# A change to a kernel

A Trainium2 kernel in raw Bass. Each change is traced through the code before it is run; then its result is given, and at the end why.

## The inputs

From the reference program:

~~~python
kernel_name = 'mk_conv_preact_d2_conv_nchw192_r2_4ca40f'
~~~

The reference program's inputs, by name, type and shape:

~~~text
x: float32 [4, 96, 128, 128]
L0_conv_ln_w: float32 [96]
L0_conv_ln_b: float32 [96]
L0_conv_q_w: float32 [96, 96]
L0_conv_q_dw: float32 [96, 1, 3, 3]
L0_conv_kv_w: float32 [48, 96]
L0_conv_kv_dw: float32 [48, 1, 3, 3]
L0_conv_proj_w: float32 [96, 96]
L0_conv_temperature: float32 [8, 1, 1]
L1_conv_w1: float32 [96, 96, 1, 1]
L1_conv_w3: float32 [96, 96, 3, 3]
L1_conv_w5: float32 [96, 96, 5, 5]
L1_conv_wd: float32 [96, 96, 3, 3]
L1_conv_wf: float32 [96, 384, 1, 1]
~~~

## The kernel

This version passes the check below. Parts that the changes do not touch are left out, as marked.

~~~python
from contextlib import ExitStack
import concourse.bass as bass
from concourse import mybir
def build_program(nc, x, ln_w, ln_b, q_w, q_dw, kv_w, kv_dw, proj_w, temperature, w1, w3, w5, wd, wf, out):
    f32, f16, bf16, i32 = mybir.dt.float32, mybir.dt.float16, mybir.dt.bfloat16, mybir.dt.int32
    ALU = mybir.AluOpType
    ACT = mybir.ActivationFunctionType
    AX = mybir.AxisListType
    B, C, H, W = x.shape
    P = 128
    HEADS, GROUPS = 8, 32
    CG = C // GROUPS
    KV = kv_w.shape[0]
    KC = KV // 2
    HD = C // HEADS
    CO = C + KV
    QK = C + KC
    EPS = 1e-5
    BANK = 512
    AR = BANK // W
    AT = H // AR
    AD = 4
    NP = CO + C
    DC = 6
# ... lines 25 to 37 left out
    OR = 3
    BPU = 4
    UR = OR * BPU
    UNITS = -(-H // UR)
    LASTB = -(-(H - (UNITS - 1) * UR) // OR)
    LASTR = H - (UNITS - 1) * UR
    PARTS_OF_T = ((0, 1), (1, 2), (3, 3))
    HC = W // 2
    PC = HC + 2
    RW = 2 * PC
    NPT = 5
    PLAIN = NPT * RW
# ... lines 50 to 55 left out
    SLOTS = 2 * (BPU + 1)
    KIND_TAPS = (2, 3, 3)
    KIND_AT = (0, 2, 5)
    PLANE_AT = (None, 0, PC)
    POINTS = (4, 3, 1, 0, 2)
# ... lines 61 to 67 stand in the diff
    with ctx:
        def sb(name, shape, dt=f32):
            return ctx.enter_context(nc.sbuf_tensor(name, shape, dt))
        START = 12
        counted = []
        def sem(name):
            counted.append(ctx.enter_context(nc.semaphore(name)))
            return counted[-1]
        def plain_sem(name):
            return ctx.enter_context(nc.semaphore(name))
        X = sb("X", [C, H * W])
# ... lines 79 to 82 left out
        GROUPS_QK = QK // GC
        Q_AT = SLOT
        WORK_AT = Q_AT + WORK
        Q = region[:, Q_AT:WORK_AT].rearrange("p (c h) -> p c h", c=CO)
        work = region[:, WORK_AT:26478]
        HL = region[:, 0:GROUPS_QK * SLOT].bitcast(f16).rearrange("p (g h e) -> p g h e", g=GROUPS_QK, h=H)
        W16 = sb("W16", [P, (2 * 8 * NRT + NLOW) * C], f16)
        taps16 = lambda k: W16[:, k * 8 * NRT * C:(k + 1) * 8 * NRT * C].rearrange("p (r x c) -> p r x c", r=NRT, x=8)
        wh = taps16(0)
        wl = taps16(1)
        wp = W16[:, 2 * 8 * NRT * C:].rearrange("p (n c) -> p n c", c=C)
        W32 = W16[0:C].bitcast(f32)
        FOLDED_AT = (2 * 8 * NRT + NLOW) * C // 2 - 5 * 5 * C
        folded = W32[:, FOLDED_AT:].rearrange("p (y n) -> p y n", y=5)
        proj = sb("proj", [C, NP])
        V = sb("V", [P, 3, 3 * CO])
# ... lines 99 to 102 left out
        cbias = sb("cbias", [P, CO])
        small = sb("small", [P, 48])
        nsums = sb("nsums", [C, 2 * AT])
        epsc = sb("epsc", [P, 2])
# ... lines 107 to 112 stand in the diff
        vr, sd, rr = (work[:, a:a + AD * AR].rearrange("p (i r) -> p i r", i=AD) for a in (2432, 2448, 2464))
        stage = [work[0:C, j * BANK:(j + 1) * BANK] for j in range(3)]
        stats = work[0:C, 6180:6180 + AT * 6].rearrange("p (t s) -> p t s", s=6)
        junk = region[0:C, 0:2 * BANK].bitcast(bf16)
        T = work[:, 1536:1536 + 2 * DM * BW].rearrange("p (i m x) -> p i m x", i=2, m=DM)
# ... lines 118 to 127 left out
        S = [work[:, a:a + VR * QK // 2].bitcast(f16).rearrange("p (r c) -> p r c", r=VR) for a in (0, 1024, 1984, 2944)]
        strip_at = lambda k: S[0] if k == 0 else S[1 + (k - 1) % 3]
        assert len(vs) == KEPT and GROUPS_QK * SLOT + 3 * VR * VP <= Q_AT + QK * H
        VBANK = (1, 2, 1, 2, 4, 5, 6, 7)
# ... lines 132 to 134 left out
        hi, hi2, lo = (ring(k) for k in range(3))
# ... lines 136 to 139 left out
        ACC_AT = Y2_AT + YR * RW
        OB_AT = ACC_AT + 3 * UR * HC
# ... lines 142 to 144 left out
        acc = f32at(ACC_AT, 3 * UR * HC).rearrange("p (i c n) -> p i c n", i=OR, c=3)
# ... lines 146 to 148 left out
        def buffers(u):
# ... lines 150 to 156 left out
            else:
                whole = f32at(OB_AT if u == 1 else cs_at, nb * NPT * PC).rearrange("p (k e) -> p k e", k=nb)
# ... lines 159 to 185 left out
        LNW, LNB, TEMP, MEAN, VAR, MG, DEV, VG, RSTD, SA, SBI, AMAX, POW, WSC, OSC, DIAG, RN, NMX, DEN, RDEN, RES0 = range(21)
        GMAX = 25
        SUM, SQ, SHIFT, SPARE, MEAN2, NSH = 31, 32, 33, 34, 35, 36
        OSC_MHALF, OSC_MSIXTH, OSC_SIXTH, OSC_THIRD, OSC_THIRDS, OSC_HALF = range(37, 43)
# ... lines 190 to 258 left out
        NPLACES = 14
        s_cv = sem("convolved_point")
        s_t1 = sem("first_point_copied")
        s_acc = sem("output_steps")
# ... lines 263 to 269 stand in the diff
        NLOADS = 13
# ... lines 271 to 277 stand in the diff
        SUMMED = (6, 7, 8)
        TAKEN = [m for m in range(LS) if m not in SUMMED]
        N_KEPT, N_MEANN, N_VGN, N_AFFN = 1, 4, 10, 12
        N_DIAG, N_RNK, N_NMX, N_ATT, N_MBLK = (N_AFFN + k for k in (3, 6, 11, 13, 14))
# ... lines 282 to 294 left out
        def place_groups(queue, signal, dst, low, at, m, k, part):
            x, z, end = PARTS[part]
            last = z - x
            queue.dma_start(dst[64:96, :, x:z - 2], low[64:96, :, x + 2:z]).then_inc(signal, 16)
            queue.dma_start(lo[64:96, at:at + m, z:end], low[64:96, k:k + m, z:end]).then_inc(signal, 16)
            queue.dma_start(lo[96:P, at:at + m, z:end - 1], low[64:96, k:k + m, z + 1:end]).then_inc(signal, 16)
        def place_first(queue, b, part, tiles=True, groups=True):
# ... lines 302 to 304 left out
            queue.wait_ge(s_l, b * UNITS * NL + 2 * part + 2 + START)
            if tiles:
                queue.dma_start(hi[C:P, 0:5, x:end], low[0:32, :, x:end]).then_inc(signal, 16)
                queue.dma_start(hi2[C:P, 0:5, x:end], low[32:64, :, x:end]).then_inc(signal, 16)
                queue.dma_start(lo[0:32, 0:5, x:end], low[64:96, :, x:end]).then_inc(s_firstlo[part], 16)
                queue.dma_start(lo[32:64, 0:5, x:end - 1], low[64:96, :, x + 1:end]).then_inc(s_firstlo[part], 16)
            if groups:
                place_groups(queue, s_firstlo[part], lo[:, 0:5], low, 0, BPU, 1, part)
        def copy_block(queue, i):
            at, to = 5 * i + BPU, 5 * (1 - i)
            for t, rows, x, end in ((hi, slice(0, P), 0, BLK), (hi2, slice(0, P), 0, BLK),
                                    (lo, slice(0, 64), 0, PART - 1), (lo, slice(0, 64), PART, BLK - 1),
                                    (lo, slice(64, 96), 0, 2 * RW - 2), (lo, slice(64, 96), PART, PART + 3 * RW - 2)):
                queue.dma_start(t[rows, to, x:end], t[rows, at, x:end]).then_inc(s_dup[i], 16)
        @block.sync
        def _(sync):
# ... lines 321 to 333 left out
            for dst, src in loads:
                sync.dma_start(dst, src).then_inc(s_w, 16)
# ... lines 336 to 345 left out
            def place_weights():
                sync.wait_ge(s_split, N_SPLIT)
# ... lines 348 to 352 left out
                for ck in (1, 2):
                    at = NPT + NRT * (ck - 1)
                    for q in range(3):
                        places.append((wp[32 * q:32 * q + 32, at:at + NRT, :], wh[64:C, :, KIND_AT[ck] + q, :]))
                for dst, src in places:
                    sync.dma_start(dst, src).then_inc(s_wt, 16)
                assert len(places) == NPLACES
            def place_low(b, u):
# ... lines 361 to 364 left out
                sync.wait_ge(s_l, (b * UNITS + u + 1) * NL + START)
                sync.dma_start(flat(hi[C:P, a:e]), flat(low[0:32])).then_inc(s_ext[i], 16)
                sync.dma_start(flat(hi2[C:P, a:e]), flat(low[32:64])).then_inc(s_ext[i], 16)
                sync.dma_start(flat(lo[0:32, a:e]), flat(low[64:96])).then_inc(s_extlo[i], 16)
                sync.dma_start(flat(lo[32:64, a:e])[:, 0:nb * BLK - 1], flat(low[64:96])[:, 1:nb * BLK]).then_inc(s_extlo[i], 16)
                for part in range(2):
                    place_groups(sync, s_extlo[i], lo[:, a:e], low, 5 * i, nb, 0, part)
            def place_second(b):
# ... lines 373 to 380 left out
                def lows_of(part, signal):
                    x, end = PARTS[part][0], PARTS[part][2]
                    sync.dma_start(lo[0:32, a:e, x:end], low[64:96, :, x:end]).then_inc(signal, 16)
                    sync.dma_start(lo[32:64, a:e, x:end - 1], low[64:96, :, x + 1:end]).then_inc(signal, 16)
                sync.wait_ge(s_l, (b * UNITS + 1) * NL + 2 + START)
# ... lines 386 to 388 left out
                sync.wait_ge(s_l, (b * UNITS + 2) * NL + START)
# ... lines 390 to 393 left out
            def write_out(b, u):
                r = LASTR if u == UNITS - 1 else UR
                rows = slice(u * UR, u * UR + r)
                if u == UNITS - 1:
                    sync.wait_ge(s_acc, (b + 1) * UNITS * NACC + START)
                else:
                    sync.wait_ge(s_res, b * (UNITS - 1) + u + 1 + START)
                sync.dma_start(out[b:b + 1, :, rows, :].rearrange("o c h w -> (o c) (h w)"), ob[:, 0:r * W]).then_inc(s_out, 16)
# ... lines 402 to 405 left out
            for b in range(B):
# ... lines 407 to 414 left out
                sync.wait_ge(s_h, (b * UNITS + 1) * NH + START)
                sync.wait_ge(s_cv, b * UNITS * NCV + START)
# ... lines 417 to 427 left out
        def _(pool):
# ... lines 429 to 466 left out
            for j in range(3):
                if j == 2:
                    pool.wait_ge(s_st, N_AFF + START)
                for d in range(3):
                    at = RES0 + (d + j - 1) % 3
                    turn = small[:, at:at + 1]
                    product = turned if d else V[:, j, :]
# ... lines 474 to 481 left out
            def split_weights():
                split = Steps(s_split)
                def step(ins):
                    split.done(ins)
                    pool.wait_ge(s_split, split.value())
                pool.wait_ge(s_fold, N_COPIES + 6 + 5)
                h = [folded[:, y].rearrange("p (x c) -> p x c", x=5) for y in range(5)]
                early, late = (W32[:, at:at + 5 * C].rearrange("p (x c) -> p x c", x=5)
                               for at in ((NRT - 2) * 4 * C, (2 * NRT - 2) * 4 * C))
                fast_at = lambda rt: (NRT - 4) * 4 * C if rt < 5 else (NRT - 2) * 4 * C if rt < 7 else FOLDED_AT + (24 if rt == 8 else 21) * C // 2
                def add(wrow, a, b_):
                    step(pool.tensor_tensor(wrow, a, b_, ALU.add))
                    return wrow
                def take(wrow, a, b_):
                    step(pool.tensor_tensor(wrow, a, b_, ALU.subtract))
                    return wrow
                def columns(rt, row):
                    pairs = row[:, 0:4].rearrange("p (k x) c -> p k x c", x=2)
                    odd, even = pairs[:, :, 1], pairs[:, :, 0]
                    at = fast_at(rt)
                    fast = W32[:, at:at + 8 * C].rearrange("p (x c) -> p x c", x=8)
                    step(pool.tensor_copy(fast[:, 0:2], odd))
                    step(pool.tensor_copy(fast[:, 2:8:5], row[:, 0:5:4]))
                    step(pool.tensor_tensor(fast[:, 3:5], row[:, 2:5:2], odd, ALU.subtract))
                    step(pool.tensor_tensor(fast[:, 5:7], even, odd, ALU.subtract))
                    step(pool.tensor_copy(wh[0:C, rt], fast))
# ... lines 508 to 514 stand in the diff
                columns(1, add(early, early, h[0]))
                add(early, h[0], h[2])
                columns(3, take(early, early, h[1]))
                add(early, h[0], h[2])
                columns(4, add(early, early, h[1]))
                columns(5, h[3])
                add(late, h[4], h[4])
                columns(6, add(late, late, h[3]))
                take(late, h[3], h[4])
                add(h[4], h[3], h[4])
                columns(7, late)
                columns(8, h[4])
                step(pool.memset(wp.rearrange("p n c -> p (n c)"), 0.0))
                assert split.n == N_SPLIT
            for b in range(B):
# ... lines 530 to 541 left out
                def first_planes():
                    _, _, pln, yb, cs = buffers(0)
                    rows = X[:, 0:(4 * OR + OR) * W].rearrange("p (r j c) -> p r c j", j=HC, c=2)
# ... lines 545 to 572 left out
                def residual(u, r):
                    pool.wait_ge(s_acc, (b * UNITS + u + 1) * NACC + START)
                    pool.tensor_tensor(ob[:, 0:r * W], ob[:, 0:r * W], X[:, bass.ds(u * UR * W, r * W)], ALU.add).then_inc(s_res, 1)
                def differences(u, whole, half):
                    n = b * UNITS + u
                    nb, _, pln, y2, _ = buffers(whole)
                    at = lambda r: y2[:, r:r + OR * (nb - 1) + 1:OR]
                    if half == 0:
                        pool.wait_ge(s_h, (n - 1) * NH + 4 + START)
                        pool.wait_ge(s_l, n * NL + START)
# ... lines 583 to 592 left out
                pool.wait_ge(s_pl, (later(b, UNITS - 2) - 1) * NPL + 6 + START)
# ... lines 594 to 601 left out
        def _(pe):
            setup = Steps(s_pt)
            mm, tr = nc.tensor.matmul, nc.tensor.transpose
# ... lines 605 to 607 left out
            for k in range(3):
                mm(ps[:, 5 + k, 0:3 * CO], onesr, dwrow[:, 3 * CO * k:3 * CO * (k + 1)], start=True, stop=True).then_inc(s_spread, 1)
# ... lines 610 to 616 left out
            for t in range(TAPS):
# ... lines 618 to 629 left out
                for m, (w, br) in enumerate(terms):
                    last = mm(ps[0:C, (4 + t // 5) % 8, t % 5 * C:(t % 5 + 1) * C], w, wfT[:, br, :],
# ... lines 632 to 634 left out
                if t == 4:
                    pe.wait_ge(s_dv, N_BOUND)
                    setup.done(mm(ps[0:C, 2, 0:CO], center, wTs, start=True, stop=True))
                    setup.done(mm(ps[:, 3, 0:CO], lnbb, wT, start=True, stop=True))
                    setup.done(mm(ps[:, 3, CO:CO + 1], ones, col(WMAX), start=True, stop=True))
            def keep_warm(bank, count):
                for _ in range(count):
                    mm(ps[:, bank, 0:P], ident[:], ident[:], start=True, stop=True)
            def group_mean(st, moment, ready, bank):
                pe.wait_ge(s_st, ready + START)
                st.done(mm(ps[0:C, bank, 0:1], gmean[:], col(moment), start=True, stop=True))
# ... lines 646 to 653 left out
            setup.done(mm(ps[0:C, 2, 0:5], ones[:, 0:C], tsums[:, 6:11], start=True, stop=True))
            keep_warm(0, 6)
            assert st.n == N_PPRE
            for b in range(B):
                st = Steps(s_pst, N_PPRE + b * NPST)
                sv = N_PRE + b * NST
                if b < 1:
                    pe.wait_ge(s_dv, N_AMAX - 1)
# ... lines 662 to 668 stand in the diff
                            last = mm(ps[:, 2 * i + r // 2, r % 2 * 256:r % 2 * 256 + NP], y1[:, i, r * W:(r + 1) * W],
                                      proj[:], start=True, stop=True)
                        last.then_inc(s_pa, 1)
                pe.wait_ge(s_pq, b * AT + AT - AD + 1 + START)
                keep_warm(0, 16)
                def depthwise(k2, lows):
                    for i in range(2):
# ... lines 676 to 681 left out
                        for c in range(DC):
# ... lines 683 to 686 left out
                            src = Q[:, bass.ds((k2 * 2 + i) * DC + c, 1), :].rearrange("p o h -> p (o h)")
                            mm(o, T[:, i, 3 * c + 1, 0:W], src, start=True, stop=False)
                            mm(o[:, 1:H], T[:, i, 3 * c, 0:W], src[:, 0:H - 1], start=False, stop=False)
                            last = mm(o[:, 0:H - 1], T[:, i, 3 * c + 2, 0:W], src[:, 1:H], start=False, stop=True)
                        last.then_inc(s_dw, 1)
# ... lines 692 to 696 left out
                def turned_values(first, count):
                    for k in range(first, first + count):
# ... lines 699 to 702 left out
                        for j in range(VR // 4):
                            last = tr(ps[:, VBANK[k], j * P:(j + 1) * P],
                                      vs[k % KEPT][:, 4 * j:4 * j + 4, :].rearrange("p r c -> p (r c)"), ident[:])
                        last.then_inc(s_vt, 1)
                def gram(k):
                    pe.wait_ge(s_S, b * VPAIRS + k + 1 + START)
                    for r in range(VR):
                        last = mm(ps[0:QK, 0, 0:2 * QK].rearrange("p (g e) -> p g e", g=GROUPS_QK),
                                  strip_at(k)[:, r, :], HL[:, :, k * VR + r, :],
                                  start=k == 0 and r == 0, stop=True, skip_group_check=True)
                    last.then_inc(s_g, 1)
# ... lines 714 to 724 left out
                st.done(mm(ps[0:C, 3, 0:KC], att[C:QK, 2 * P:2 * P + C], ident[C:QK, C:QK], start=True, stop=True))
                turned_values(EARLY + 1, 2)
                pe.wait_ge(s_st, sv + N_RNK + START)
                st.done(mm(ps[0:C, 0, 0:KC], att[C:QK, P:P + C], att[C:QK, P + C:P + QK], start=True, stop=True))
                turned_values(EARLY + 3, 2)
                pe.wait_ge(s_st, sv + N_ATT + START)
                st.done(mm(ps[:, 3, 0:C], att[0:C, 3 * P:4 * P], pT[:], start=True, stop=True))
# ... lines 732 to 734 left out
                for k in range(SETS):
                    if k == 1:
                        pe.wait_ge(s_vc, (b + 1) * VPAIRS + START)
                    for j in range(AR):
                        if k >= 2 and j % 2 == 0:
                            pe.wait_ge(s_x1, (b * SETS + k - 2) * 2 + j // 2 + 1 + START)
                        mm(ps[0:C, 4 * (k % 2) + j, :], mblk[VP * j:VP * (j + 1), :],
                           vT[VP * j:VP * (j + 1), k * BANK:(k + 1) * BANK], start=True, stop=True).then_inc(s_o, 1)
                pe.wait_ge(s_x1, (b * SETS + SETS - 1) * 2 + START)
                keep_warm(0, 4)
                group_mean(st, MEAN2, sv + N_MEAN2, 7)
# ... lines 746 to 756 stand in the diff
                                pe.wait_ge(s_h, n * NH + 4 + START)
                                pe.wait_ge(s_firstp[0], (b + 1) * FIRSTP + START)
                            else:
                                pe.wait_ge(s_dup[1 - i], (b * 5 + k2 + i) * DUP + START)
                                if halves:
                                    pe.wait_ge(s_h, n * NH + 4 + START)
                                    pe.wait_ge(s_sec, (b + 1) * SECP + START)
# ... lines 764 to 780 stand in the diff
                        if halves and g == 2:
# ... lines 782 to 789 stand in the diff
                            rts = [(p, 0)] + ([(SECOND[p], 1)] if p in SECOND else [])
                            steps = []
                            for rt, second in rts:
                                for x_ in range(KIND_TAPS[ck]):
                                    steps.append((wh[:, rt, KIND_AT[ck] + x_, :], window(hi, P, second, x_)))
# ... lines 795 to 802 stand in the diff
                            if split and ck == 0:
                                if first:
                                    pe.wait_ge(s_firstlo[g // 2], (b + 1) * FIRSTLO + START)
                                elif halves and g == 0:
                                    pe.wait_ge(s_seclo, (b + 1) * SECLO + START)
                                else:
                                    pe.wait_ge(s_extlo[i], (b * 5 + k2 + i) * EXTLO + START)
                                for at_, w, src in late:
                                    mm(at_, w, src, start=False, stop=True, skip_group_check=True)
                            for k, (w, src) in enumerate(steps):
# ... lines 813 to 826 stand in the diff
            act.wait_ge(s_pool0, NPOOL)
            for k in range(3):
                act.wait_ge(s_spread, k + 1)
                act.activation(rawdw.rearrange("p m d -> p (m d)")[:, 3 * CO * k:3 * CO * (k + 1)], ps[:, 5 + k, 0:3 * CO],
# ... lines 831 to 859 left out
            def deviation(products, bank, scaled=0):
                act.wait_ge(s_pst, products + START)
# ... lines 862 to 866 left out
            for b in range(B):
                sv = N_PRE + b * NST
                act.wait_ge(s_st, sv + START)
                act.wait_ge(s_l, b * UNITS * NL + START)
# ... lines 871 to 912 left out
                def next_sums(c, j, loads, first=False):
# ... lines 914 to 918 left out
                    if first:
                        total.then_inc(s_nsh, 1)
                        act.wait_ge(s_nsh, b * 2 + 1 + START)
                        act.activation(col(NSH), nsums[:, 0:1], ACT.Copy, scale=-1.0 / BANK).then_inc(s_nsh, 1)
# ... lines 923 to 947 left out
                def values_out(first, count):
                    for k in range(first, first + count):
                        act.wait_ge(s_vt, b * VPAIRS + k + 1 + START)
                        act.activation(vT[:, k * BANK:(k + 1) * BANK], ps[:, VBANK[k], :], ACT.Copy).then_inc(s_vc, 1)
# ... lines 952 to 969 left out
                def squared(k, half, parts, n):
                    width = 4 * BANK // parts
                    act.wait_ge(s_xs, b * (SETS + 2) + n + START)
                    act.activation(junk[:, 0:width], X[:, bass.ds(k * 4 * BANK + half * width, width)], ACT.Square,
# ... lines 974 to 983 left out
                one = buffers(0)[2][:, 1:5, 4 * RW:5 * RW].rearrange("p k (c j) -> p k c j", c=2)[:, :, :, 1:1 + HC]
# ... lines 985 to 988 left out
                def rows_normed(u, whole):
                    y2 = buffers(whole)[3]
                    r = YR if whole < UNITS - 1 else LASTR - 1
                    act.activation(y2[:, 0:r].rearrange("p r (c j) -> p r c j", c=2)[:, :, :, 1:1 + HC],
                                   X[:, bass.ds((u * UR + 1) * W, r * W)].rearrange("p (r j c) -> p r c j", j=HC, c=2),
                                   ACT.Identity, bias=col(SBI), scale=col(SA)).then_inc(s_y2, 1)
                def highs(u, i, whole, midway):
                    n = b * UNITS + u
                    nb, _, pln, _, cs = buffers(whole)
                    a, e = new_slots(whole, i)
                    def copied(part, done):
                        x, z, end = PARTS[part]
                        act.wait_ge(s_h, n * NH + done + START)
                        act.activation(hi2[0:C, a:e, x:z], hi[0:C, a:e, x:z], ACT.Copy).then_inc(s_h, 1)
                        act.activation(hi2[0:C, a:e, z:end], hi[0:C, a:e, z:end], ACT.Copy).then_inc(s_h, 1)
                    def plain(dst, part):
                        x, z, end = PARTS[part]
                        src = pln[:, :, 3 * RW:PLAIN] if part == 0 else pln[:, :, 0:3 * RW]
                        act.activation(dst[0:C, a:e, x:z], src, ACT.Copy, scale=1.0 if whole else col(SA)).then_inc(s_h, 1)
                    def sums(dst, part):
                        x, z, end = PARTS[part]
                        src = cs[part]
                        act.activation(dst[0:C, a:e, z:end], src, ACT.Copy, scale=1.0 if whole else col(SA)).then_inc(s_h, 1)
                    if whole == 0:
# ... lines 1013 to 1023 left out
                        midway()
                        copied(1, 6)
                    elif whole == 1:
                        act.wait_ge(s_pl, (later(b, 1) - 1) * NPL + 3 + START)
                        plain(hi, 0)
                        act.wait_ge(s_pl, (later(b, 1) - 1) * NPL + 4 + START)
                        sums(hi, 0)
                        copied(0, 2)
                        act.wait_ge(s_pl, (later(b, 1) - 1) * NPL + 7 + START)
                        plain(hi, 1)
                        act.wait_ge(s_pl, later(b, 1) * NPL + START)
                        sums(hi, 1)
                        midway()
                        copied(1, 6)
                    else:
                        act.wait_ge(s_pl, (later(b, u) - 1) * NPL + 6 + START)
                        plain(hi, 1)
                        plain(hi, 0)
                        act.wait_ge(s_pl, later(b, u) * NPL + START)
                        sums(hi, 0)
                        sums(hi, 1)
                        midway()
                        copied(1, 4)
                        copied(0, 4)
                def copy_shared(u, i, k2):
                    n = b * UNITS + u
                    act.wait_ge(s_ext[i], (b * 5 + k2 + i) * EXT + START)
                    act.wait_ge(s_extlo[i], (b * 5 + k2 + i) * EXTLO + START)
                    act.wait_ge(s_cv, n * NCV + START)
# ... lines 1053 to 1064 stand in the diff
                    def midway():
                        if whole > 1:
                            first_point(m, i, BPU)
                        if ahead:
                            rows_normed(m + 2, ahead)
                    act.wait_ge(s_cv, n * NCV + START)
                    if whole > 1:
                        act.wait_ge(s_dup[1 - i], (b * 5 + k2 + i) * DUP + START)
                    highs(m + 1, 1 - i, whole, midway)
                    if whole > 1:
                        copy_shared(m, i, k2)
                act.wait_ge(s_st, sv + N_AFF2 + START)
                highs(0, 0, 0, lambda: rows_normed(1, 1))
                place_first(act, b, 1, tiles=False)
                first_point(0, 0, BPU)
                window(0, 0, 0, 1, 2)
                act.wait_ge(s_l, (b * UNITS + 2) * NL + START)
                place_groups(act, s_extlo[1], lo[:, slice(*new_slots(1, 1))], buffers(1)[1], 5, BPU, 0, 1)
                PAIRS = (UNITS - 3) // 2
                with act.Fori(0, PAIRS - 1) as k2:
                    window(k2 * 2 + 1, 1, k2, 2, 2)
                    window(k2 * 2 + 2, 0, k2 + 1, 2, 2)
                window(UNITS - 4, 1, PAIRS - 1, 2, 2)
                window(UNITS - 3, 0, PAIRS, 2, UNITS - 1)
                window(UNITS - 2, 1, PAIRS, UNITS - 1, 0)
                first_point(UNITS - 1, 0, LASTB)
        @block.vector
        def _(dve):
            v = nc.vector
            setup = Steps(s_dv)
            def link(steps, ins):
                steps.done(ins)
                dve.wait_ge(steps.s, steps.value())
            def statistics(first, end):
                for k in range(first, end):
                    m = TAKEN[k]
                    dve.wait_ge(s_first[m], 16)
                    for t in range(XL):
                        v.bn_stats(stats[:, k * XL + t, :], X[:, (m * XL + t) * BANK:(m * XL + t + 1) * BANK]).then_inc(s_bn, 1)
# ... lines 1104 to 1131 left out
            def spread_of(st, product, bank, var, spread):
                dve.wait_ge(s_pst, product + START)
# ... lines 1134 to 1180 left out
            for b in range(B):
# ... lines 1182 to 1187 left out
                def scaled(t, i, last=False):
# ... lines 1189 to 1192 left out
                    if last:
                        for r in range(AR):
                            step = v.scalar_tensor_tensor(Q[:, :, t * AR + r:t * AR + r + 1].rearrange("p c o -> p (c o)"),
                                                          ps[:, 2 * i + r // 2, r % 2 * 256:r % 2 * 256 + CO],
                                                          rr[:, i, r:r + 1], cbias[:], ALU.mult, ALU.add)
                        step.then_inc(s_pq, 1)
# ... lines 1199 to 1270 left out
                whole, logits, kscale = att[0:QK, 0:QK], att[0:C, 2 * P:2 * P + KC], att[C:QK, P + C:P + QK]
# ... lines 1272 to 1364 left out
                def planes(u, whole):
                    n = b * UNITS + u
                    nb, _, pln, y2, cs = buffers(whole)
                    rows = y2.rearrange("p r e -> p (r e)")
                    slot = lambda k: pln[:, :, k * RW:(k + 1) * RW]
                    at = lambda r, count: rows[:, r * RW:r * RW + nb * OR * RW].rearrange("p (k e) -> p k e", k=nb)[:, :, 0:count * RW]
                    done = lambda k: dve.wait_ge(s_pl, (later(b, u) - 1) * NPL + k + START)
                    dve.wait_ge(s_l, n * NL + START)
# ... lines 1373 to 1376 left out
                    def wide(steps=1):
                        v.tensor_tensor(pln[:, :, 0:3 * RW], at(2, 3), at(0, 3), ALU.subtract).then_inc(s_pl, steps)
# ... lines 1379 to 1381 left out
                    def points_1():
                        v.scalar_tensor_tensor(slot(3), slot(3), -2.0, slot(4), ALU.mult, ALU.add).then_inc(s_pl, 1)
                        v.scalar_tensor_tensor(slot(4), at(1, 1), -2.0, slot(4), ALU.mult, ALU.add).then_inc(s_pl, 1)
# ... lines 1385 to 1397 left out
                def second_done(k):
                    dve.wait_ge(s_pl, (later(b, 1) - 1) * NPL + k + START)
# ... lines 1400 to 1403 left out
                def second_unit_first_half():
                    dve.wait_ge(s_l, (b * UNITS + 1) * NL + START)
                    dve.wait_ge(s_y2, later(b, 1) + START)
                    dve.wait_ge(s_h, b * UNITS * NH + 6 + START)
# ... lines 1408 to 1421 left out
                def lows(u, i, k2, whole, part=None):
# ... lines 1423 to 1428 left out
                    if whole > 1:
                        dve.wait_ge(s_ext[1 - i], (b * 5 + k2) * EXT + START)
                        dve.wait_ge(s_extlo[1 - i], (b * 5 + k2) * EXTLO + START)
                    def low_of(x, end, src):
                        if whole == 0:
                            v.scalar_tensor_tensor(low[:, :, x:end], src, col(SA), hi[0:C, a:e, x:end],
                                                   ALU.mult, ALU.subtract).then_inc(s_l, 1)
                            return
                        v.tensor_tensor(low[:, :, x:end], src, hi[0:C, a:e, x:end], ALU.subtract).then_inc(s_l, 1)
                    def plain(part, high):
                        x, z, end = PARTS[part]
                        dve.wait_ge(s_h, n * NH + high + START)
                        low_of(x, z, pln[:, :, 3 * RW:PLAIN] if part == 0 else pln[:, :, 0:3 * RW])
                    def sums(part, high):
                        x, z, end = PARTS[part]
                        dve.wait_ge(s_h, n * NH + high + START)
                        low_of(z, end, cs[part])
                    if whole < 2:
                        plain(part, (1, 5)[part])
                        sums(part, (2, 6)[part])
                    else:
                        plain(1, 1)
                        plain(0, 2)
# ... lines 1452 to 1461 stand in the diff
                    step = lambda dst, g, factor, src: v.scalar_tensor_tensor(
                        row(dst), product(i, g, blocks), col(factor), row(src), ALU.mult, ALU.add).then_inc(s_acc, 1)
                    dve.wait_ge(s_t1, n + 1 + START)
                    dve.wait_ge(s_cv, n * NCV + 2 + START)
                    dve.wait_ge(s_acc, n * NACC + START)
                    step(2, 1, OSC_MSIXTH, 1)
                    step(1, 1, OSC_SIXTH, 1)
                    dve.wait_ge(s_cv, n * NCV + 3 + START)
                    dve.wait_ge(s_acc, n * NACC + 1 + START)
# ... lines 1471 to 1487 stand in the diff
                    for c in range(2):
# ... lines 1489 to 1499 stand in the diff
                    middle_outputs(m - 1, BPU)
                    lows(m + 1, 1 - i, k2 + i, whole)
                    last_rows(m - 1, 1 - i, BPU)
                    outer_outputs(m - 1, BPU)
                    first_rows(m, i, BPU)
                dve.wait_ge(s_st, sv + N_AFF2 + START)
                dve.wait_ge(s_split, N_SPLIT)
# ... lines 1507 to 1515 left out
                first_rows(0, 0, BPU)
                with dve.Fori(0, (UNITS - 3) // 2) as k2:
                    window(k2 * 2 + 1, 1, k2, 2)
                    window(k2 * 2 + 2, 0, k2 + 1, 2)
                window(UNITS - 2, 1, (UNITS - 3) // 2, UNITS - 1)
# ... lines 1521 to 1528 stand in the diff
                    kinds = acc[:, r, 1:3, 0:n * HC].rearrange("p c (k j) -> p c k j", j=HC)
# ... lines 1530 to 1536 stand in the diff
def kernel(**inputs):
    import numpy as _np
    import concourse.bacc as _bacc
    from concourse import mybir as _mybir
# ... lines 1541 to 1543 left out
    for name in _INS:
        a = _np.ascontiguousarray(inputs[name])
        arrays[f"in_{name}_dram"] = a
        args.append(nc.dram_tensor(f"in_{name}_dram", a.shape, _mybir.dt.from_np(a.dtype), kind="ExternalInput").ap())
    shape = inputs['x'].shape
    args.append(nc.dram_tensor("out_0_dram", shape, _mybir.dt.float32, kind="ExternalOutput").ap())
# ... lines 1550 to 1552 left out
~~~

## The check

Each version is built for the chip and then run in the instruction-level simulator with its race detector on. The run must end, and the outputs must be finite and agree with the reference within bounds. A version can fail by a data race, a semaphore race, a deadlock, NaN or inf, wrong values, a read of memory that it has not written, or a refusal by the build. The simulator fills memory that was never written with NaN and refuses most reads of bytes that still belong to an earlier tile.

## Change 1, to the kernel above

~~~diff
--- before.py
+++ after.py
@@ -61,7 +61,7 @@
     SECOND = {0: 5, 1: 6, 3: 7, 4: 8}
     NRT = 9
     NLOW = NPT + 2 * NRT
-    BANKS = ((0, 2, 0, 4, 6), (2, 0, 2, 4, 6), (0, 2, 0, 4, 2))
+    AHEAD, SHARED = (0, 768, None, 3072, None), (1536, 2304)
     KCOL = 256
     unit_blocks = lambda u: LASTB if u == UNITS - 1 else BPU
     ctx = ExitStack()
@@ -107,6 +107,12 @@
         amask = sb("amask", [C, KC])
         tsums = sb("tsums", [C, 3 * (AT // 4) + 2])
         ps = ctx.enter_context(nc.psum_tensor("ps", [P, 8, BANK], f32))
+        products = ps[0:C].rearrange("p b n -> p (b n)")
+        def product_at(i, g):
+            return SHARED[i] if AHEAD[g] is None else AHEAD[g]
+        def product(i, g, blocks):
+            at = product_at(i, g)
+            return products[:, at:at + 3 * KCOL].rearrange("p (c n) -> p c n", c=3)[:, :, 0:blocks * HC]
         pq = region[:, 0:2 * AR * CO].rearrange("p (i r c) -> p i r c", i=2, r=AR)
         y1 = work[0:C, 0:AD * BANK].rearrange("p (i n) -> p i n", i=AD)
         sq = [t.rearrange("p (r c) -> p r c", r=AR) for t in (region[:, 1152:1152 + AR * C], work[:, 2048:2048 + AR * C])]
@@ -263,7 +269,7 @@
         s_res = sem("residual_added")
         s_pre = sem("last_unit_residual_added")
         s_out = sem("output_written")
-        NPL, NH, NL, NCV, NACC = 8, 8, 4, 5, 11
+        NPL, NH, NL, NCV, NACC = 8, 8, 4, 5, 10
         NFP, NPL0 = 13, 9
         later = lambda b, u: b * (UNITS - 1) + u
         s_wt = plain_sem("weights_placed")
@@ -271,7 +277,7 @@
         N_BOUND, N_RES, N_QKS, N_AMAX, N_WSC = 6, 9, 17, 22, 25
         N_COPIES = 4
         N_TURNED = 3 * (3 + 2) + 1
-        N_SPLIT = 12 + NRT * 6 + 2
+        N_SPLIT = 13 + NRT * 6 + 2
         NPOOL = 18
         N_MEAN, N_VG, N_AFF = 3, 10, 12
         N_PRE, N_PPRE = 12, 2
@@ -508,7 +514,8 @@
                     for x, end in ((0, 5), (5, 8)) if rt == 8 else ((0, 8),):
                         step(pool.tensor_tensor(wl[0:C, rt, x:end], fast[:, x:end], wh[0:C, rt, x:end], ALU.subtract))
                 columns(0, h[0])
-                columns(2, h[2])
+                step(pool.tensor_scalar(early, h[2], 1.5, None, ALU.mult))
+                columns(2, early)
                 add(early, h[2], h[2])
                 add(early, early, h[1])
                 add(early, early, early)
@@ -662,7 +669,7 @@
                 with pe.Fori(0, AT // AD) as t4:
                     for i in range(AD):
                         n = b * AT + t4 * AD + i
-                        pe.wait_ge(s_acc, (b * UNITS - 1) * NACC + (5, 9, 8, 0)[i] + START)
+                        pe.wait_ge(s_acc, (b * UNITS - 1) * NACC + (2, 8, 8, 7)[i] + START)
                         pe.wait_ge(s_y1, n + 1 + START)
                         pe.wait_ge(s_pq, n + 1 - AD + START)
                         for r in range(AR):
@@ -746,11 +753,11 @@
                 keep_warm(0, 4)
                 group_mean(st, VG, sv + N_VG2, 7)
                 keep_warm(0, 22)
-                def unit(u, i, k2, first, blocks, last_unit=False, halves=False):
+                def unit(u, i, k2, first, blocks, halves=False):
                     n = b * UNITS + u
                     at = 5 * i
                     for g, p in enumerate(POINTS):
-                        bank = BANKS[2 if last_unit else i][g]
+                        place = product_at(i, g)
                         if g == 0:
                             if first:
                                 pe.wait_ge(s_wt, NPLACES * 16)
@@ -764,17 +771,13 @@
                                 else:
                                     pe.wait_ge(s_h, (n + 1) * NH + START)
                                     pe.wait_ge(s_ext[i], (b * 5 + k2 + i) * EXT + START)
+                            pe.wait_ge(s_t1, n + START)
+                        elif g == 1:
                             pe.wait_ge(s_acc, (n - 1) * NACC + 2 + START)
-                        elif g == 1:
-                            pe.wait_ge(s_acc, (n - 1) * NACC + 5 + START)
-                        elif g == 2:
-                            pe.wait_ge(s_t1, n + 1 + START)
                         elif g == 3:
-                            pe.wait_ge(s_acc, (n - 1) * NACC + 8 + START)
-                        elif last_unit:
-                            pe.wait_ge(s_acc, n * NACC + 2 + START)
-                        else:
-                            pe.wait_ge(s_acc, (n - 1) * NACC + 9 + START)
+                            pe.wait_ge(s_acc, (n - 1) * NACC + 7 + START)
+                        elif g == 4:
+                            pe.wait_ge(s_acc, n * NACC + 4 + START)
                         if first and g == 2:
                             pe.wait_ge(s_h, n * NH + 8 + START)
                             pe.wait_ge(s_firstp[1], (b + 1) * FIRSTP + START)
@@ -782,8 +785,12 @@
                             pe.wait_ge(s_h, (n + 1) * NH + START)
                             pe.wait_ge(s_ext[i], (b * 5 + k2 + i) * EXT + START)
                         split, late = g == 0 or (first or halves) and g == 2, []
+                        cleared = set()
                         for c, ck in enumerate((1, 2, 0)):
-                            o = ps[0:C, bank:bank + 2, :].rearrange("p b n -> p (b n)")[:, ck * KCOL:ck * KCOL + blocks * HC]
+                            column = place + ck * KCOL
+                            o = products[:, column:column + blocks * HC]
+                            opens = g < 4 and (g != 2 or column // BANK not in cleared)
+                            cleared.add(column // BANK)
                             def window(t, rows, second, x):
                                 a = (sum_at(p) if ck == 0 else plain_at(p) + PLANE_AT[ck]) + x
                                 return t[0:rows, at + second:at + second + blocks, a:a + HC]
@@ -795,8 +802,7 @@
                                     steps.append((wl[:, rt, KIND_AT[ck] + x_, :], window(hi2, P, second, x_)))
                             n_high = len(steps)
                             if ck == 0:
-                                rows = 64 * len(rts)
-                                steps.append((wp[0:rows, p, :], window(lo, rows, 0, 0)))
+                                steps.append((wp[:, p, :], window(lo, P, 0, 0)))
                             else:
                                 for rt, second in rts:
                                     steps.append((wp[0:96, NPT + NRT * (ck - 1) + rt, :], window(lo, 96, second, 0)))
@@ -813,14 +819,15 @@
                                 if split and ck > 0 and k >= n_high:
                                     late.append((o, w, src))
                                     continue
-                                last = mm(o, w, src, start=k == 0, stop=k == len(steps) - 1, skip_group_check=split and ck > 0)
+                                last = mm(o, w, src, start=opens and k == 0, stop=k == len(steps) - 1,
+                                          skip_group_check=g in (2, 4) or split and ck > 0)
                         last.then_inc(s_cv, 1)
                 unit(0, 0, 0, True, BPU)
                 unit(1, 1, 0, False, BPU, halves=True)
                 with pe.Fori(1, (UNITS - 1) // 2) as k2:
                     unit(k2 * 2, 0, k2, False, BPU)
                     unit(k2 * 2 + 1, 1, k2, False, BPU)
-                unit(UNITS - 1, 0, (UNITS - 1) // 2, False, LASTB, True)
+                unit(UNITS - 1, 0, (UNITS - 1) // 2, False, LASTB)
                 assert st.n == NPST
         @block.scalar
         def _(act):
@@ -1053,12 +1060,9 @@
                     copy_block(act, i)
                 def first_point(u, i, blocks):
                     n = b * UNITS + u
-                    bank = BANKS[i][0]
                     act.wait_ge(s_cv, n * NCV + 1 + START)
-                    act.wait_ge(s_acc, (n - 1) * NACC + 7 + START)
-                    act.activation(acc[:, 1, :, 0:blocks * HC],
-                                   ps[0:C, bank:bank + 2, :].rearrange("p b n -> p (b n)")[:, 0:3 * KCOL]
-                                   .rearrange("p (c n) -> p c n", c=3)[:, :, 0:blocks * HC],
+                    act.wait_ge(s_acc, (n - 1) * NACC + 6 + START)
+                    act.activation(acc[:, 1, :, 0:blocks * HC], product(i, 0, blocks),
                                    ACT.Copy, scale=col(OSC_MHALF)).then_inc(s_t1, 1)
                 def window(m, i, k2, whole, ahead):
                     n = b * UNITS + m
@@ -1452,10 +1456,6 @@
                         dve.wait_ge(s_pl, later(b, u) * NPL + START)
                         sums(0, 3)
                         sums(1, 4)
-                def product(i, g, blocks):
-                    bank = BANKS[i][g]
-                    return ps[0:C, bank:bank + 2, :].rearrange("p b n -> p (b n)")[:, 0:3 * KCOL] \
-                        .rearrange("p (c n) -> p c n", c=3)[:, :, 0:blocks * HC]
                 def first_rows(u, i, blocks):
                     n = b * UNITS + u
                     row = lambda r: acc[:, r, :, 0:blocks * HC]
@@ -1471,17 +1471,16 @@
                     step(0, 2, OSC_SIXTH, 2)
                     dve.wait_ge(s_acc, n * NACC + 2 + START)
                     step(1, 2, OSC_THIRD, 1)
-                    step(2, 2, OSC_THIRDS, 2)
                 def last_rows(u, i, blocks):
                     n = b * UNITS + u
                     row = lambda r: acc[:, r, :, 0:blocks * HC]
                     step = lambda dst, g, factor: v.scalar_tensor_tensor(
                         row(dst), product(i, g, blocks), col(factor), row(dst), ALU.mult, ALU.add).then_inc(s_acc, 1)
                     dve.wait_ge(s_cv, n * NCV + 4 + START)
-                    dve.wait_ge(s_acc, n * NACC + 7 + START)
+                    dve.wait_ge(s_acc, n * NACC + 6 + START)
                     step(0, 3, OSC_HALF)
                     dve.wait_ge(s_cv, n * NCV + 5 + START)
-                    step(2, 4, OSC)
+                    step(2, 4, OSC_THIRDS)
                 def outputs(u, blocks, rows):
                     grid = ob.rearrange("p (k i j c) -> p c i k j", i=OR, j=HC, c=2)[:, :, :, 0:blocks]
                     kind = lambda c: acc[:, rows, c, 0:blocks * HC].rearrange("p i (k j) -> p i k j", j=HC)
@@ -1489,11 +1488,11 @@
                         v.tensor_tensor(grid[:, c, rows], kind(1 + c), kind(0), ALU.add).then_inc(s_acc, 1)
                 def middle_outputs(u, blocks):
                     n = b * UNITS + u
-                    dve.wait_ge(s_acc, n * NACC + 5 + START)
+                    dve.wait_ge(s_acc, n * NACC + 4 + START)
                     dve.wait_ge(s_out, n * 16 + START)
                     outputs(u, blocks, slice(1, 2))
                 def outer_outputs(u, blocks):
-                    dve.wait_ge(s_acc, (b * UNITS + u) * NACC + 9 + START)
+                    dve.wait_ge(s_acc, (b * UNITS + u) * NACC + 8 + START)
                     outputs(u, blocks, slice(0, 3, 2))
                 def window(m, i, k2, whole):
                     planes(m + 1, whole)
@@ -1521,8 +1520,8 @@
                 middle_outputs(UNITS - 2, BPU)
                 last_rows(UNITS - 2, 1, BPU)
                 outer_outputs(UNITS - 2, BPU)
-                first_rows(UNITS - 1, 2, LASTB)
-                dve.wait_ge(s_acc, (b * UNITS + UNITS - 1) * NACC + 5 + START)
+                first_rows(UNITS - 1, 0, LASTB)
+                dve.wait_ge(s_acc, (b * UNITS + UNITS - 1) * NACC + 4 + START)
                 rows = X[:, (UNITS - 1) * UR * W:].rearrange("p (r j c) -> p c r j", j=HC, c=2)
                 for r in range(OR):
                     n = len(range(r, LASTR, OR))
@@ -1530,7 +1529,7 @@
                     v.tensor_tensor(kinds, kinds, rows[:, :, r:LASTR:OR], ALU.add).then_inc(s_pre, 1)
                 dve.wait_ge(s_pre, (b + 1) * OR + START)
                 middle_outputs(UNITS - 1, LASTB)
-                last_rows(UNITS - 1, 2, LASTB)
+                last_rows(UNITS - 1, 0, LASTB)
                 outer_outputs(UNITS - 1, LASTB)
 _INS = ['x', 'L0_conv_ln_w', 'L0_conv_ln_b', 'L0_conv_q_w', 'L0_conv_q_dw', 'L0_conv_kv_w', 'L0_conv_kv_dw',
         'L0_conv_proj_w', 'L0_conv_temperature', 'L1_conv_w1', 'L1_conv_w3', 'L1_conv_w5', 'L1_conv_wd', 'L1_conv_wf']
~~~

### Trace

1. The hunks in order.
 - `BANKS` is replaced by `AHEAD, SHARED = (0, 768, None, 3072, None), (1536, 2304)`, which are flat PSUM columns.
 - `products`, `product_at` and `product` become common to PE, ACT and DVE.
 - `NACC` goes from 11 to 10. `N_SPLIT` gains 1.
 - Pool adds `step(pool.tensor_scalar(early, h[2], 1.5, None, ALU.mult))`, and `columns(2, early)` follows.
 - The projection waits on `s_acc` become `(2, 8, 8, 7)`.
 - `unit` loses `last_unit`. Its waits at g=0, 1, 3, 4 change, and the one at g=2 goes.
 - `opens`/`cleared` choose the start flags. The `lo` matmul of kind 0 always takes 128 rows.
 - ACT `first_point` reads `product(i, 0, blocks)` after count 6.
 - DVE drops `step(2, 2, OSC_THIRDS, 2)`. `last_rows` uses `OSC_THIRDS` for g=4, and counts 5, 7, 9 become 4, 6, 8.
 - The last unit uses index 0.

2. Geometry. The projection writes `y1[..., r * W:(r + 1) * W]` to 128 partitions, so W=128, HC=64 and four blocks fill 256 columns. With H=128, UNITS is 11 and LASTB is 3. In 512-column banks:
 - g0 is 0–767: bank 0 and the lower half of bank 1.
 - g1 is 768–1535: the upper half of bank 1 and bank 2.
 - The place of g2 and g4 at i=0 is 1536–2303: bank 3 and the lower half of bank 4.
 - At i=1 it is 2304–3071: the upper half of bank 4 and bank 5.
 - g3 is 3072–3839: bank 6 and half of bank 7.

 Every 256-column piece stays inside one bank. Banks 1 and 4 each hold halves of two products.

3. Do the start flags destroy a partial sum? Kinds run 1, 2, 0. For g2 at i=0 the columns are 1792 (bank 3, opens), 2048 (bank 4, opens) and 1536 (bank 3, no start). The first start cleared the bits of all of bank 3, so kind 0 overwrites. At i=1 they are 2560 (bank 5, opens), 2816 (bank 5, no start) and 2304 (bank 4, opens). The late low matmuls of a split g2 are issued before kind 0's steps and add where bits are set. g3 lies elsewhere, so g4, with no start, adds to g2 everywhere. The next unit's clearing of bank 4 comes after g4 in PE order. The Trainium skill's PSUM page gives exactly this bank × quadrant rule, so accumulation is sound.

4. Is g0 sound? In split g0, kinds 1 and 2 start in banks 0 and 1, the late steps add, then `opens` for kind 0 clears bank 0 only after kind 1 is finished. g1 starts twice in bank 2, but its first group is complete by then. Closed.

5. Is the sum the same? Formerly row 2 received THIRDS·g2 + OSC·g4; now it receives THIRDS·(g2 + 1.5·g4). The factor definition is left out, but its name gives two thirds, so the two agree. Kernel row 2 serves only point p=2, which has no `SECOND` entry, and `h[2]` itself is left intact for later adds.

6. Does `early` overlap `fast`? `early` starts at float 7·256=1792; `fast_at(2)` is 5·256=1280 and runs to 1791. The fp16 destination `wh[0:C, 2]` lies below both. One added `step` matches 12→13 in `N_SPLIT`. The operand is fp32 in SBUF, legal on GpSimd.

7. Are rows 64–127 of the wider low operand written? `wp` is cleared whole by `pool.memset(...)`. Lines 348 to 352, with some placements, are left out. `lo[64:96]` and `lo[96:P]` receive `z:end` and `z:end - 1`, all the sums of a part, p=2 included. The window reads 64 of 66 columns, so the missing final element is not touched. The blocks are those already read for the neighbouring points. No NaN is seen here.

8. Counts per unit. `first_rows` gives 1–4, middle outputs 5–6, `last_rows` 7–8, outer outputs 9–10. `first_point` waits for 6 before overwriting row 1: correct. `last_rows` at 6 follows all first-row steps. `outer_outputs` at 8 follows both updates. For b=0 the projection asks at most −10+8+12=10, below START=12.

9. Deadlock? In unit m, g4 waits for count 4, hence DVE `first_rows(m)`, which needs `s_cv` +3 and `s_t1` m+1 but never g4. `last_rows(m-1)` needs g4 of m−1, enabled by `first_rows(m-1)` in the previous window. ACT `first_point(m)` waits for g0 of m and for middle outputs of m−1, placed before `lows` and `last_rows`. At m=0, 5 and 10 no cycle appears in the printed lines.

10. Byte reuse. g0 waits `s_t1` n. g1 waits count 2 of n−1, after both g1 reads; that also lies beyond count 8 of n−2, the last reader of the same shared place. g3 waits count 7 of n−1. g4 waits count 4 of n, after the g2 reads. By bytes every overwrite is ordered.

11. By banks, is bank 1 safe? ACT reads g0 of unit n after `act.wait_ge(s_cv, n * NCV + 1 + START)`, columns 512–767 included. PE proceeds to g1, whose only new wait is `s_acc, (n - 1) * NACC + 2`. Its kind 0 writes 768–1023, also bank 1. `s_t1` of n is first implied at g4. Partitions 0–63 are the same on both sides. Nothing orders this ACT read with this PE write. The old g1 stood in other banks.

12. Is bank 4 safe? For unit 2 (i=0), g2 kind 2 writes 2048–2303. For unit 1 (i=1), `step(2, 4, OSC_THIRDS)` reads 2304–2559, bank 4. The latest `s_acc` wait before g2 of unit 2 is 10+2 plus START, while that read is count 18. g3's wait for 17 comes afterwards and does not cover 18 either. DVE `last_rows(1)` sits in window 2, while PE works on unit 2, so overlap is quite natural. The swapped parity (unit 3 kind 0 at 2304 against unit 2 at 2048–2303) repeats it through the loop.

13. The other half of bank 1: g0 of n+1 against DVE's g1 read of n closes, since g4 of n waited for count 4. The projection also closes: banks 0–1 at 2, banks 2–5 at 8, banks 6–7 at 7.

14. The Trainium skill's PSUM page says two engines on the same bank × quadrant collide even at disjoint columns, and asks for guarding by bank. Steps 11 and 12 break that with no ordering edge, while arithmetic, counts and bytes close. The bank 1 pair is met first, in unit 0. The remaining doubt is whether the detector judges the pair by bank or only by bytes. A PSUM bank conflict is the likelier forecast.

Verdict before the run: it fails with a data race (chance of passing: 39 in 100).

### Result

The version failed with a data race.

~~~text
PsumBankConflict: PSUM bank conflict (core 0): Activation READ(ps) and the earlier PE WRITE(ps) both use PSUM bank 1, partitions 0-31, and nothing orders them: the earlier instruction is PE instruction #951 and engine Activation is only synchronized with PE instructions through #914.
Prior Instruction I-2701 :  PE Matmult out=[dt.float32@ps_set+768:[[4096, 96], [1, 256]]] in=[dt.float16@region_set+20064:[[52956, 128], [990, 4], [1, 64]], dt.float16@W16_set+14112:[[16032, 128], [1, 96]]] start_tensor_calc=False stop_tensor_calc=True tile_size=(128, 128) tile_position=(0, 0)  update:S[convolved_point]++1
Current Instruction I-9118 : ACT Activation wait:S[output_steps]>=8 out=[dt.float32@region_set+23406:[[26478, 96], [1, 768]]] in=[dt.float32@ps_set:[[4096, 96], [1, 768]], 0, dt.float32@small_set+37:[[48, 96], [1, 1]], 0] func=ActivationFunctionType.Copy  update:S[first_point_copied]++1
~~~

## Trying a fix

Step 11 found this fault. PE instruction #951 writes `ps_set+768`, the kind 0 columns of g1, while the Activation copy reads columns 0 to 767; both use bank 1. The copy's wait for `output_steps` 8 is unit 0's (-10+6+12). A repair needs `s_t1` of n+1 before g1; step 12's bank 4 needs count 8 before g2.

~~~diff
--- before.py
+++ after.py
@@ -774,5 +774,8 @@
                             pe.wait_ge(s_t1, n + START)
                         elif g == 1:
+                            pe.wait_ge(s_t1, n + 1 + START)
                             pe.wait_ge(s_acc, (n - 1) * NACC + 2 + START)
+                        elif g == 2:
+                            pe.wait_ge(s_acc, (n - 1) * NACC + 8 + START)
                         elif g == 3:
                             pe.wait_ge(s_acc, (n - 1) * NACC + 7 + START)
~~~

The copy of g0 now ends before g1 enters bank 1, and the last g4 read ends before the next g2 enters bank 4. Neither wait seems to close a cycle: `first_point` itself waits only for g0 and earlier outputs, and g3 already waited for count 7 of the same `last_rows`. No count or space changes. Left-out waits, the wider low operand and the numerical bounds, all hidden until now, remain the risk. Chance of passing: 85 in 100.

The patched version passed the check.

The run confirms that the two added waits pass the check without a deadlock; the patched version was not run on a chip. The patch cures the bank 1 fault: g1 no longer overlaps ACT's copy. The g2 wait closes step 12's pair by the code, but no run tested that line alone. It gives up the overlap of g2 with `last_rows` of the unit before. The packed columns and the dropped DVE step stay.

## Why change 1 failed

The rule that decides is exclusion by bank × quadrant: two engines' accesses to one need an ordering edge even where no byte is shared. It comes from the Trainium skill's PSUM page. Before the change, `BANKS` kept g0 and g1 in separate bank pairs, 0–1 and 2–3, swapped by parity.

On a chip. A chip would be harmed if the two accesses overlap: that page measures a ScalarE read against a TensorE write in one bank × quadrant as a collision, disjoint columns included. Not run on a chip.

The trace in hindsight. Step 11 decided it. It puts one range too narrow, "Partitions 0–63 are the same on both sides": both operands span 96 partitions, 0–95, and the message names 0–31.

Step 6 is false with "7·256=1792" and "5·256=1280": `hi[C:P]` receives 32 rows, so C is 96, giving 7·384=2688 and 1920–2687. The destination is 768–1151, so its conclusion holds.

Step 10 is false for unit 0 of a later image where it names count 8 of n−2 as the last reader of the same shared place. The unit before it, `UNITS - 1`, also has index 0, so that reader is count 8 of n−1. The projection's waits for 8 order it, so the step's conclusion holds.

The result settles step 14's doubt: the checker judges by bank. Step 12's bank 4 conflict was not the one reported, and no run isolated it. Step 2 assumed H=128. Step 7 rested partly on left-out lines (`PARTS`, `sum_at` and some placements); step 5 took the factor from its name.

To carry over. When products are packed so that two share a PSUM bank, check each engine's reads and writes of one half against every other engine's reads and writes of the other half, in both directions, by bank × quadrant and not by column.
